# A change to a kernel

A Trainium2 kernel in raw Bass. Each change is traced through the code before it is run; then its result is given, and at the end why.

## The inputs

From the reference program:

~~~python
kernel_name = 'mk_audio_tower_d1_tok_audfeat512_r4_9cf363'
~~~

The reference program's inputs, by name, type and shape:

~~~text
x: float32 [64, 750, 2]
L0_tok_W: float32 [256, 128]
L0_tok_b: float32 [128]
L0_tok_gamma: float32 [128]
L0_tok_beta: float32 [128]
L0_attn_in_proj_w: float32 [384, 128]
L0_attn_in_proj_b: float32 [384]
L0_attn_out_proj_w: float32 [128, 128]
L0_attn_out_proj_b: float32 [128]
L0_attn_t: float32 [8]
L0_ffn_router_w: float32 [16, 128]
L0_ffn_gate_w: float32 [16, 128, 256]
L0_ffn_up_w: float32 [16, 128, 256]
L0_ffn_down_w: float32 [16, 256, 128]
~~~

## The kernel

This version passes the check below. Parts that the changes do not touch are left out, as marked.

~~~python
from contextlib import ExitStack
import numpy as np
import concourse.bass as bass
from concourse import mybir
F32 = mybir.dt.float32
U32 = mybir.dt.uint32
I32 = mybir.dt.int32
ALU = mybir.AluOpType
ACT = mybir.ActivationFunctionType
AX_X = mybir.AxisListType.X
P = 128
B = 64
S = 10
T = S // 2
D = 128
H = 8
DH = D // H
E = 16
F = 256
TOPK = 2
TOK = B * S
CHUNKS = S + 1
WROW = 2 * F + F
MAXB = TOK // P
NOV = (TOK * TOPK - E) // P
BLK = E + 1
ROWS = E * TOK
ROW = D + 3
TAIL = 4
NBUF = 4
FILL = 10
EPS_TOK = 1e-3
EPS_LN = 1e-5
FAR = -1e30
EARLY = 2
C_ID = 0
C_TRI = C_ID + P
C_ONE = C_TRI + P
C_HEAD = C_ONE + P
C_IOTA = C_HEAD + (2 * S - 1) * H
C_EBASE = C_IOTA + E
C_PAR = C_EBASE + E
C_DIST = C_PAR + P
C_THR = C_DIST + T * S
C_BLK = C_THR + MAXB - 1
C_DST = C_BLK + NOV
C_TOK = C_DST + TOPK * T
C_WQKV = C_TOK + T
C_WOUT = C_WQKV + 3 * D
C_WROUTE = C_WOUT + D
C_BQKV = C_WROUTE + E
C_END = C_BQKV + 3
# ... lines 53 to 70 left out
def audio_tower(nc, first, rows_d, gb, t_head, table, toks, expert_w, out):
    with ExitStack() as ctx:
        def sb(name, shape, dt=F32):
            return ctx.enter_context(nc.sbuf_tensor(name, shape, dt))
        def sem(name):
            return ctx.enter_context(nc.semaphore(name))
        ps = ctx.enter_context(nc.psum_tensor("ps", [P, 8, 512], F32))
# ... lines 78 to 113 left out
        x2T = sb("x2T", [P, T, P])
        top = sb("top", [P, T, 8])
        topi = sb("topi", [P, T, 8], U32)
        oh = sb("oh", [P, T, TOPK, E])
# ... lines 118 to 134 left out
        ctl = sb("ctl", [1, 1 + 2 * NOV], I32)
        blank = sb("blank", [P, FILL, ROW])
        xs = sb("xs", [P, NBUF, ROW])
        meta = sb("meta", [P, BLK + NOV, 3])
        xsT = sb("xsT", [P, NBUF, P])
        sg = sb("sg", [P, NBUF, F])
        hid = sb("hid", [P, NBUF, 2, P])
        ys = sb("ys", [P, NBUF, D])
        yi = sb("yi", [P, NBUF], U32)
        yb = sb("yb", [P, T, TOPK, D])
        iota = sb("iota", [P, TOK])
        comb = sb("comb", [P, TAIL, TOK])
        yt = sb("yt", [P, TAIL, D])
        acc = sb("acc", [P, T, D])
        fin = sb("fin", [P, T, D])
        disp = nc.dram_tensor("disp", [ROWS, ROW], F32).ap()
        ybuf = nc.dram_tensor("ybuf", [TOPK * TOK, D], F32).ap()
        in_first = sem("in_first")
        in_rows = sem("in_rows")
        in_ln = sem("in_ln")
        in_head = sem("in_head")
        in_table = sem("in_table")
        in_expert = sem("in_expert")
        zeros_set = sem("zeros_set")
        ones_set = sem("ones_set")
        s_blank = sem("s_blank")
        s_filled = sem("s_filled")
        dv = sem("dv")
        var_ready = sem("var_ready")
        rstd_ready = sem("rstd_ready")
# ... lines 165 to 173 left out
        q_ready = sem("q_ready")
        v_ps = sem("v_ps")
        v_ready = sem("v_ready")
        bias_ready = sem("bias_ready")
        prod_first = sem("prod_first")
# ... lines 179 to 186 left out
        oT_ready = sem("oT_ready")
        a_ps = sem("a_ps")
        eps_set = sem("eps_set")
        ln_ready = sem("ln_ready")
        stats_ready = sem("stats_ready")
        x2_copied = sem("x2_copied")
        x2_ready = sem("x2_ready")
        h2_ready = sem("h2_ready")
        x2T_ps = sem("x2T_ps")
        x2T_ready = sem("x2T_ready")
        lg_ps = sem("lg_ps")
        top_ready = sem("top_ready")
        ed_ready = sem("ed_ready")
        lnw_ready = sem("lnw_ready")
# ... lines 201 to 227 left out
        yb_in = [sem(f"yb_in{n}") for n in range(2)]
        fin_ready = sem("fin_ready")
        s_out = sem("s_out")
        ident = cst[:, C_ID:C_ID + P]
        outW = cst[:, C_WOUT:C_WOUT + D]
        routeW = cst[:, C_WROUTE:C_WROUTE + E]
        KEYS, QUERIES, VALUES = 0, 6, 3
        SCORES = (0, 1, 3, 4, 5)
        HEADS, ROUTE = 2, (6, 7)
        IDLE = 5
        FREED = 2
        QUAD = 32
        FIRST_HALF = 3
        KEY_ORDER = (0, 4, 1, 8, 5, 2, 9, 6, 3, 7)
        SPLIT = EARLY * P
        GATE, ROWS_T, RESULT = (1, 3, 4, 0), 5, (7, 2)
        FIRST_ROWS = (5, 7, 2)
        HALVES = ((0, 3), (3, T))
        SENT_Y = BLK - TAIL
        def products(engine, i, a=0, b=S):
            q = ps[:, QUERIES, i * P:(i + 1) * P] if i < EARLY else qT[:, i * P - SPLIT:(i + 1) * P - SPLIT]
            return engine.tensor_tensor(
                prod[:, i, a * P:b * P].rearrange("p (k r b) -> p k r b", k=b - a, r=2),
                q.rearrange("p (r b) -> p r b", r=2).unsqueeze(1).broadcast_to([P, b - a, 2, B]),
                kT[:, a * B:b * B].rearrange("p (k b) -> p k b", k=b - a).unsqueeze(2)
                .broadcast_to([P, b - a, 2, B]), ALU.mult)
        def count_ps():
            return ps[:, SCORES[0], 2 * P:2 * P + E]
        def weights_ps(i):
            return ps[:, SCORES[i], 0:S * H]
        def twice(t):
            return (xnT[:, 2 * t:2 * t + 2, :, :],
                    ps[:, t, P:2 * P].rearrange("p (r b) -> p r b", r=2).unsqueeze(2).broadcast_to([P, 2, 2, B]))
        def stream_ps(t):
            return ps[:, SCORES[t], 3 * P:3 * P + D]
        OVER_ROWS = 4
        def combined(t):
            return ps[:, (6, 3)[t // 4], (t % 4) * D:(t % 4 + 1) * D]
        block = ctx.enter_context(nc.Block())
        @block.sync
        def _(sp):
            sp.dma_start(xw[:, :], first).then_inc(in_first, 16)
            sp.dma_start(headT[:, :], t_head.partition_broadcast(2)).then_inc(in_head, 16)
            sp.wait_ge(s_blank, 2)
            sp.wait_ge(in_table, 16)
            sp.dma_start(disp.rearrange("(p n r) c -> p n (r c)", p=P, r=FILL),
                         blank[:, :, :].rearrange("p r c -> p (r c)").unsqueeze(1)
                         .broadcast_to([P, ROWS // P // FILL, FILL * ROW])).then_inc(s_filled, 16)
            for g in range(0, E, NBUF):
                sp.dma_start(expW[:, g * WROW:(g + NBUF) * WROW],
                             expert_w[:, g * WROW:(g + NBUF) * WROW]).then_inc(in_expert, 16)
            sp.dma_start(iota[:, :], toks.partition_broadcast(P)).then_inc(in_toks, 16)
            sp.wait_ge(zeros_set, 1)
            sp.dma_start(ybuf.rearrange("(p n) c -> p n c", p=P),
                         zeros[:, :].unsqueeze(1).broadcast_to([P, TOPK * T, D])).then_inc(y_clear, 16)
            sp.wait_ge(s_disp, 16 * T * TOPK)
            for u in range(NBUF):
                sp.dma_start(xs[:, u, :], disp[u * TOK:u * TOK + P, :]).then_inc(xs_in[u], 16)
            with sp.Fori(1, E // NBUF) as g:
                for u in range(NBUF):
                    row = sp.snap((g * NBUF + u) * TOK)
                    sp.wait_ge(xs_used, g * NBUF + (u - NBUF + 1))
                    sp.dma_start(xs[:, u, :], disp[bass.ds(row, P), :]).then_inc(xs_in[u], 16)
            sp.wait_ge(ctl_ready, 1)
            owner = sp.snap(sp.value_load(ctl[0:1, 1:2], min_val=0, max_val=E - 1) * WROW)
            sp.dma_start(expW[:, E * WROW:], expert_w[:, bass.ds(owner, WROW)]).then_inc(in_owner, 16)
            n_over = sp.value_load(ctl[0:1, 0:1], min_val=0, max_val=NOV)
            row = sp.value_load(ctl[0:1, 1 + NOV:2 + NOV], min_val=0, max_val=ROWS // P - 1) * P
            sp.wait_ge(xs_used, E - NBUF + 1)
            sp.dma_start(xs[:, 0, :], disp[bass.ds(row, P), :]).then_inc(xs_in[0], 16)
            for u in range(NBUF):
                sp.wait_ge(y_out[u], 16 * (SENT_Y // NBUF + (u < SENT_Y % NBUF)))
            yv = ybuf.rearrange("(p t j) c -> p t j c", p=P, j=TOPK)
            for n, (a, b) in enumerate(HALVES):
                sp.dma_start(yb[:, a:b, :, :], yv[:, a:b, :, :]).then_inc(yb_in[n], 16)
            with sp.If(n_over > 1):
                with sp.Fori(1, NOV) as i:
                    with sp.If(i < n_over):
                        row = sp.snap(sp.value_load(ctl[0:1, bass.ds(i + (1 + NOV), 1)],
                                                    min_val=0, max_val=ROWS // P - 1) * P)
                        sp.wait_ge(comb_ps, i + (TAIL - 1))
                        sp.dma_start(xs[:, 0, :], disp[bass.ds(row, P), :]).then_inc(xs_over, 16)
                        owner = sp.snap(sp.value_load(ctl[0:1, bass.ds(i + 1, 1)],
                                                      min_val=0, max_val=E - 1) * WROW)
                        sp.dma_start(expW[:, E * WROW:], expert_w[:, bass.ds(owner, WROW)]).then_inc(w_over, 16)
            sp.wait_ge(fin_ready, 1)
            sp.dma_start(out.rearrange("b (t r) d -> r b t d", r=2)[0], fin[0:B, :, :]).then_inc(s_out, 16)
            sp.wait_ge(s_out, 16 * 2)
        @block.gpsimd
        def _(pool):
            nc.gpsimd.memset(blank[:, :, :], 0.0).then_inc(s_blank, 1)
            pool.wait_ge(s_blank, 1)
            nc.gpsimd.memset(blank[:, :, D:ROW], float(4 * TOPK * TOK)).then_inc(s_blank, 1)
            pool.wait_ge(in_table, 16)
            pool.wait_ge(in_ln, 16)
            pool.wait_ge(xn_ready, T)
            nc.gpsimd.tensor_tensor(hb[:, :, :], h[:, :, :], gbo[:, 2, :].unsqueeze(1).broadcast_to([P, T, D]),
                                    ALU.add).then_inc(hb_ready, 1)
            pool.wait_ge(k_ready, 1)
            pool.wait_ge(q_ready, 1)
            for i in range(EARLY, T):
                products(nc.gpsimd, i).then_inc(prod_ready, 1)
            def dispatch(t, j):
                if t == 0 and j == 0:
                    pool.wait_ge(s_filled, 16)
                pool.wait_ge(slot_ready, t + 1)
                pool.wait_ge(weight_ready, TOPK * t + j + 1)
                pool.wait_ge(x2_copied if j else x2_ready, t + 1)
                nc.gpsimd.indirect_dma_start(
                    out=disp, out_offset=bass.IndirectOffsetOnAxis(ap=slot[:, t, j:j + 1], axis=0),
                    in_=pay[:, j, t, :], in_offset=None).then_inc(s_disp, 16)
            for t in range(T):
                for j in range(TOPK):
                    dispatch(t, j)
            def scatter(u, done):
                nc.gpsimd.indirect_dma_start(
                    out=ybuf, out_offset=bass.IndirectOffsetOnAxis(ap=yi[:, u:u + 1], axis=0),
                    in_=ys[:, u, :], in_offset=None, bounds_check=TOPK * TOK - 1,
                    oob_is_err=False).then_inc(done, 16)
            pool.wait_ge(y_clear, 16)
            with pool.Fori(0, SENT_Y // NBUF) as g:
                for u in range(NBUF):
                    pool.wait_ge(y_ready, g * NBUF + (u + 1))
                    pool.sem_inc(y_taken, 1)
                    scatter(u, y_out[u])
            for e in range(SENT_Y // NBUF * NBUF, SENT_Y):
                pool.wait_ge(y_ready, e + 1)
                scatter(e % NBUF, y_out[e % NBUF])
        @block.scalar
        def _(act):
# ... lines 358 to 362 left out
            def inverse_deviation(n, kind, a, b):
                nc.scalar.activation(lnv[:, a:b], mv[:, a:b, 1], ACT.Ln,
                                     bias=eps[:, kind:kind + 1]).then_inc(ln_ready, 1)
                act.wait_ge(ln_ready, n)
                nc.scalar.activation(rstd[:, a:b], lnv[:, a:b], ACT.Exp, scale=-0.5).then_inc(rstd_ready, 1)
            act.wait_ge(eps_set, 2)
            for n in range(4):
                act.wait_ge(var_ready, n + 1)
                inverse_deviation(n + 1, n // 2, *HALVES[n % 2])
            act.wait_ge(in_table, 16)
            for t in range(0, T, 2):
                act.wait_ge(xnT_ps, t + 1)
                nc.scalar.copy(*twice(t)).then_inc(xnT_even, 1)
            nc.scalar.activation(rest[:, :], cst[:, C_TRI:C_TRI + P], ACT.Identity, bias=cst[:, C_ONE:C_ONE + 1],
                                 scale=-1.0).then_inc(rest_ready, 1)
            act.wait_ge(qk_ps, 1)
            nc.scalar.activation(kT[:, :], ps[:, 0:2, :].rearrange("p a b -> p (a b)")[:, 0:TOK],
                                 ACT.Identity, bias=cst[:, C_BQKV + 1:C_BQKV + 2]).then_inc(k_ready, 1)
            act.wait_ge(qk_ps, 2)
            nc.scalar.copy(qT[:, :], ps[:, QUERIES + 1, 0:TOK - SPLIT]).then_inc(q_ready, 1)
            act.wait_ge(v_ps, 1)
            nc.scalar.copy(v[:, :], ps[:, VALUES:VALUES + 3, :].rearrange("p a b -> p (a b)")[:, 0:S * D]
                           ).then_inc(v_ready, 1)
            def exponent(i):
                act.wait_ge(sub_ready, i + 1)
                nc.scalar.activation(weights_ps(i), sc[:, i % 2, :], ACT.Exp).then_inc(exp_ready, 1)
            def take_scores(i):
                act.wait_ge(sT_ps, i + 1)
                nc.scalar.copy(sT[:, i, :], ps[0:S * H, SCORES[i], P:2 * P]).then_inc(sT_ready, 1)
            def take_heads(j):
                act.wait_ge(o_ps, j + 1)
                nc.scalar.activation(oT[:, j, :], ps[:, HEADS, 0:P], ACT.Identity,
                                     bias=cst[:, C_BQKV + 2:C_BQKV + 3]).then_inc(oT_ready, 1)
            def stream_deviation(t):
                act.wait_ge(stats_ready, t + 1)
                inverse_deviation(5 + t, 1, t, t + 1)
            def take_normal_T(t):
                act.wait_ge(x2T_ps, t + 1)
                nc.scalar.copy(x2T[:, t, :], ps[:, ROUTE[t % 2], 0:P]).then_inc(x2T_ready, 1)
            def keep_stream(t):
                nc.scalar.copy(h2[:, t, :], stream_ps(t)).then_inc(h2_ready, 1)
                nc.scalar.copy(pay[:, 1, t, 0:D], pay[:, 0, t, 0:D]).then_inc(x2_copied, 1)
            def weight_sum(t):
                act.wait_ge(top_ready, t + 1)
                nc.scalar.activation(ed[:, t:t + 1], top[:, t, 0:1], ACT.Exp, bias=top[:, t, 1:2],
                                     scale=-1.0).then_inc(ed_ready, 1)
                act.wait_ge(ed_ready, t + 1)
                nc.scalar.activation(lnw[:, t:t + 1], ed[:, t:t + 1], ACT.Ln,
                                     bias=cst[:, C_ONE:C_ONE + 1]).then_inc(lnw_ready, 1)
            def weights(t):
                act.wait_ge(lnw_ready, t + 1)
                nc.scalar.activation(pay[:, 0, t, D + 1:D + 2], lnw[:, t:t + 1], ACT.Exp,
                                     scale=-1.0).then_inc(weight_ready, 1)
                act.wait_ge(weight_ready, TOPK * t + 1)
                nc.scalar.activation(pay[:, 1, t, D + 1:D + 2], ed[:, t:t + 1], ACT.Copy,
                                     scale=pay[:, 0, t, D + 1:D + 2]).then_inc(weight_ready, 1)
            take_scores(0)
            exponent(0)
            take_scores(1)
            take_scores(2)
            exponent(1)
            exponent(2)
            take_heads(0)
            take_scores(3)
            stream_deviation(0)
            take_heads(1)
            exponent(3)
            take_normal_T(0)
            take_scores(4)
            stream_deviation(1)
            keep_stream(0)
            take_heads(2)
            take_normal_T(1)
            exponent(4)
            weight_sum(0)
            stream_deviation(2)
            weights(0)
            keep_stream(1)
            for j in range(3, T):
                take_heads(j)
                take_normal_T(j - 1)
                weight_sum(j - 2)
                stream_deviation(j)
                weights(j - 2)
                keep_stream(j - 1)
            weight_sum(T - 2)
            take_normal_T(T - 1)
            weights(T - 2)
            keep_stream(T - 1)
            weight_sum(T - 1)
            weights(T - 1)
            nc.scalar.activation(actw[:, :], ones[:, 0:1], ACT.Silu)
            def take_rows(b, src, e, bank=ROWS_T):
                act.wait_ge(xsT_ps, e + 1)
                nc.scalar.copy(xsT[:, b, :], ps[:, bank, 0:P]).then_inc(xsT_ready, 1)
                nc.scalar.copy(meta[:, bass.ds(e, 1), :].rearrange("p a c -> p (a c)"),
                               xs[:, src, D:ROW]).then_inc(xs_used, 1)
            def silu(b, e):
                act.wait_ge(g_ps, e + 1)
                nc.scalar.activation(sg[:, b, :], ps[:, GATE[b], 0:F], ACT.Silu).then_inc(sg_ready, 1)
            def take_result(b, n, e):
                act.wait_ge(y_ps, e + 1)
                nc.scalar.copy(yt[:, n, :], ps[:, RESULT[b], 0:D]).then_inc(yt_ready, 1)
            AHEAD = 3
            for e in range(AHEAD):
# ... lines 468 to 474 left out
                if e + AHEAD < BLK:
                    take_rows((e + AHEAD) % NBUF, (e + AHEAD) % NBUF, e + AHEAD)
                if e - 2 >= SENT_Y:
                    take_result(e % 2, e - 2 - SENT_Y, e - 2)
            for e in range(BLK - 2, BLK):
                take_result(e % 2, e - SENT_Y, e)
            n_over = act.value_load(ctl[0:1, 0:1], min_val=0, max_val=NOV)
            with act.If(n_over > 1):
                with act.Fori(1, NOV) as i:
                    with act.If(i < n_over):
                        take_rows(0, 0, i + E, OVER_ROWS)
                        silu(0, i + E)
                        take_result(0, 0, i + E)
            act.wait_ge(fin_ready, 1)
            act.dma_start(out.rearrange("b (t r) d -> r b t d", r=2)[1], fin[B:P, :, :]).then_inc(s_out, 16)
        @block.vector
        def _(dve):
            count = [0]
            def mark(ins):
                count[0] += 1
                ins.then_inc(dv, 1)
                return count[0]
            def need(step):
                dve.wait_ge(dv, step)
            nc.vector.memset(zeros[:, :], 0.0).then_inc(zeros_set, 1)
            nc.vector.memset(ones[:, :], 1.0).then_inc(ones_set, 1)
            nc.vector.memset(eps[:, 0:1], EPS_TOK).then_inc(eps_set, 1)
            nc.vector.memset(eps[:, 1:2], EPS_LN).then_inc(eps_set, 1)
            nc.vector.memset(ctl[:, :], 0).then_inc(hid_ready, 1)
# ... lines 504 to 518 left out
            def scale(n, a, b, centred):
                dve.wait_ge(rstd_ready, n)
                need(centred)
                for t in range(a, b):
                    got = mark(nc.vector.scalar_tensor_tensor(h[:, t, :], pg[:, t, :], rstd[:, t:t + 1],
                                                              gbo[:, 1, :], ALU.mult, ALU.add))
                need(got)
                nc.vector.sem_inc(h_ready, 1)
# ... lines 527 to 533 left out
            def normal(n, a, b):
                dve.wait_ge(rstd_ready, n)
                for t in range(a, b):
                    nc.vector.tensor_scalar(xn[:, t, :], h[:, t, :], mv[:, t, 0:1], rstd[:, t:t + 1],
                                            ALU.subtract, ALU.mult).then_inc(xn_ready, 1)
# ... lines 539 to 550 left out
            need(mark(nc.vector.scalar_tensor_tensor(sig[:, 1, :], sig[:, 0, :], 2.0, sig[:, 0, :],
                                                     ALU.mult, ALU.mult)))
            need(mark(nc.vector.tensor_scalar(sig[:, 2, :], sig[:, 1, :], 1e-37, None, ALU.max)))
            need(mark(nc.vector.reciprocal(sig[:, 3, :], sig[:, 2, :])))
            dve.wait_ge(in_table, 16)
            need(mark(nc.vector.tensor_tensor(
                bias[:, :, :].rearrange("r t (k h) -> r (t k) h", h=H),
                cst[0:2, C_DIST:C_DIST + T * S].unsqueeze(2).broadcast_to([2, T * S, H]),
                sig[:, 3, :].unsqueeze(1).broadcast_to([2, T * S, H]), ALU.mult)))
            nc.vector.tensor_scalar(bias[:, :, :], bias[:, :, :], FAR, None, ALU.max).then_inc(bias_ready, 1)
            nc.vector.tensor_copy(pay[:, :, :, D], cst[:, C_DST:C_TOK].rearrange("p (j t) -> p j t", j=TOPK))
            nc.vector.tensor_copy(pay[:, :, :, D + 2], cst[:, C_TOK:C_WQKV].unsqueeze(1).broadcast_to([P, TOPK, T]))
            dve.wait_ge(qk_ps, 2)
            dve.wait_ge(k_ready, 1)
            for i in range(EARLY):
                for a in range(0, S, S // 2):
                    products(nc.vector, i, a, a + S // 2).then_inc(prod_first, 1)
            def minus_max(i):
                b = i % 2
                dve.wait_ge(scores_ps, i + 1)
                s = ps[:, SCORES[i], 0:S * H].rearrange("p (k h) -> p k h", h=H)
                need(mark(nc.vector.tensor_reduce(mx[:, b, :], s.rearrange("p k h -> p h k"), AX_X, ALU.max)))
                nc.vector.tensor_tensor(
                    sc[:, b, :].rearrange("p (k h) -> p k h", h=H), s,
                    mx[:, b, :].unsqueeze(1).broadcast_to([P, S, H]), ALU.subtract).then_inc(sub_ready, 1)
            def stream_stats(t):
                dve.wait_ge(a_ps, t + 1)
                need(mark(nc.vector.bn_stats(stats[:, t, :], stream_ps(t))))
                nc.vector.bn_aggr(mv[:, t, :], stats[:, t, :]).then_inc(stats_ready, 1)
            def normalised(t):
                dve.wait_ge(rstd_ready, 5 + t)
                nc.vector.tensor_scalar(pay[:, 0, t, 0:D], stream_ps(t), mv[:, t, 0:1], rstd[:, t:t + 1],
                                        ALU.subtract, ALU.mult).then_inc(x2_ready, 1)
            softened = {}
            def soften(i):
                b = i % 2
                dve.wait_ge(exp_ready, i + 1)
                need(mark(nc.vector.tensor_reduce(den[:, b, :], weights_ps(i).rearrange("p (k h) -> p h k", h=H),
                                                  AX_X, ALU.add)))
                need(mark(nc.vector.reciprocal(rden[:, b, :], den[:, b, :])))
                softened[i] = mark(nc.vector.tensor_tensor(
                    weights_ps(i).rearrange("p (k h) -> p k h", h=H),
                    weights_ps(i).rearrange("p (k h) -> p k h", h=H),
                    rden[:, b, :].unsqueeze(1).broadcast_to([P, S, H]), ALU.mult))
            def weigh(i):
                dve.wait_ge(v_ready, 1)
                need(softened[i])
                nc.vector.tensor_tensor(
                    prodv[:, i, :].rearrange("p (n d) -> p n d", d=DH),
                    v[:, :].rearrange("p (n d) -> p n d", d=DH),
                    weights_ps(i).unsqueeze(2).broadcast_to([P, S * H, DH]), ALU.mult).then_inc(pv_dve, 1)
            def route(i):
                dve.wait_ge(lg_ps, i + 1)
                lg = ps[:, ROUTE[i % 2], P:P + E]
                nc.vector.max(top[:, i, :], lg).then_inc(top_ready, 1)
                dve.wait_ge(top_ready, i + 1)
                need(mark(nc.vector.max_index(topi[:, i, :], top[:, i, :], lg)))
                need(mark(nc.vector.tensor_tensor(
                    oh[:, i, :, :], cst[:, C_IOTA:C_IOTA + E].unsqueeze(1).broadcast_to([P, TOPK, E]),
                    topi[:, i, 0:TOPK].unsqueeze(2).broadcast_to([P, TOPK, E]), ALU.is_equal)))
                nc.vector.tensor_tensor(mask[:, i, :], oh[:, i, 0, :], oh[:, i, 1, :], ALU.add).then_inc(mask_ready, 1)
            def place(t):
                dve.wait_ge(rank_ps, t + 1)
                need(mark(nc.vector.tensor_tensor(spick[:, t, :, :], oh[:, t, :, :],
                                                  count_ps().unsqueeze(1).broadcast_to([P, TOPK, E]), ALU.mult)))
                with nc.allow_low_precision(reason="one whole number below 2**24 among zeros"):
                    nc.vector.tensor_reduce(slot[:, t, :], spick[:, t, :, :], AX_X, ALU.add).then_inc(slot_ready, 1)
            minus_max(0)
            soften(0)
            weigh(0)
            minus_max(1)
            minus_max(2)
            soften(1)
            weigh(1)
            stream_stats(0)
            soften(2)
            normalised(0)
            weigh(2)
            minus_max(3)
            stream_stats(1)
            soften(3)
            normalised(1)
            weigh(3)
            route(0)
            minus_max(4)
            stream_stats(2)
            soften(4)
            normalised(2)
            weigh(4)
            place(0)
            route(1)
            stream_stats(3)
            place(1)
            normalised(3)
            route(2)
            place(2)
            stream_stats(4)
            route(3)
            normalised(4)
            place(3)
            route(4)
            place(4)
            dve.wait_ge(cnt_ps, 1)
            cnt = ps[0:1, SCORES[0], 2 * P:2 * P + E]
            need(mark(nc.vector.tensor_tensor(chosen[:, :], cnt, cst[0:1, C_EBASE:C_EBASE + E], ALU.subtract)))
            need(mark(nc.vector.tensor_tensor(ovm[:, :, :], chosen[:, :].unsqueeze(2).broadcast_to([1, E, MAXB - 1]),
                                              cst[0:1, C_THR:C_BLK].unsqueeze(1).broadcast_to([1, E, MAXB - 1]),
                                              ALU.is_gt)))
            need(mark(nc.vector.tensor_reduce(nov[:, :], ovm[:, :, :], AX_X, ALU.add)))
            need(mark(nc.vector.tensor_tensor_scan(novi[:, :], cst[0:1, C_ONE:C_ONE + E], nov[:, :], 0.0,
                                                   ALU.mult, ALU.add)))
            mark(nc.vector.tensor_copy(ctl[0:1, 0:1], novi[0:1, E - 1:E]))
            need(mark(nc.vector.tensor_tensor(
                eom[:, :, :], novi[0:1, :].unsqueeze(1).broadcast_to([1, NOV, E]),
                cst[0:1, C_BLK:C_BLK + NOV].unsqueeze(2).broadcast_to([1, NOV, E]), ALU.is_le)))
            mark(nc.vector.tensor_tensor(eov[:, :, :], eom[:, :, :], nov[0:1, :].unsqueeze(1)
                                         .broadcast_to([1, NOV, E]), ALU.mult))
            need(mark(nc.vector.tensor_reduce(eof[:, :], eom[:, :, :], AX_X, ALU.add)))
            mark(nc.vector.tensor_reduce(eob[:, :], eov[:, :, :], AX_X, ALU.add))
            need(mark(nc.vector.tensor_scalar(eof2[:, :], eof[:, :], float(E - 1), None, ALU.min)))
            mark(nc.vector.tensor_copy(ctl[0:1, 1:1 + NOV], eof2[:, :]))
            need(mark(nc.vector.scalar_tensor_tensor(eor[:, :], eof2[:, :], float(MAXB), cst[0:1, C_BLK:C_BLK + NOV],
                                                     ALU.mult, ALU.add)))
            need(mark(nc.vector.tensor_tensor(eor2[:, :], eor[:, :], eob[:, :], ALU.subtract)))
            need(mark(nc.vector.tensor_scalar(eor[:, :], eor2[:, :], 1.0, float(ROWS // P - 1), ALU.add, ALU.min)))
            need(mark(nc.vector.tensor_copy(ctl[0:1, 1 + NOV:], eor[:, :])))
            nc.vector.sem_inc(ctl_ready, 1)
            def gated(b, e):
                dve.wait_ge(sg_ready, e + 1)
                nc.vector.tensor_tensor(hid[:, b, :, :].rearrange("p c s -> p (c s)"), sg[:, b, :],
                                        ps[:, GATE[b], F:2 * F], ALU.mult).then_inc(hid_ready, 1)
            def result(b, u, e):
                dve.wait_ge(y_ps, e + 1)
                nc.vector.tensor_copy(yi[:, u:u + 1], meta[:, bass.ds(e, 1), 0:1].rearrange("p a c -> p (a c)"))
                nc.vector.tensor_scalar(ys[:, u, :], ps[:, RESULT[b], 0:D],
                                        meta[:, bass.ds(e, 1), 1:2].rearrange("p a c -> p (a c)"), None,
                                        ALU.mult).then_inc(y_ready, 1)
            def spread(n, e):
                dve.wait_ge(xs_used, e + 1)
                dve.wait_ge(in_toks, 16)
                m = meta[:, bass.ds(e, 1), :].rearrange("p a c -> p (a c)")
                nc.vector.tensor_scalar(comb[:, n, :], iota[:, :], m[:, 2:3], m[:, 1:2],
                                        ALU.is_equal, ALU.mult).then_inc(comb_ready, 1)
            def finish(n, e):
                if not isinstance(e, int) or e >= NBUF:
                    dve.wait_ge(y_out[n], (e - n) * (16 // NBUF))
                result(n % 2, n, e)
# ... lines 698 to 714 left out
            with dve.If(n_over > 1):
                with dve.Fori(1, NOV) as i:
                    with dve.If(i < n_over):
                        gated(0, i + E)
                        spread(0, i + E)
                        dve.wait_ge(comb_ps, i + TAIL)
                        nc.vector.tensor_copy(ctl[0:1, 1:2], ctl[0:1, 1:2])
            dve.wait_ge(h2_ready, T)
            for n, (a, b) in enumerate(HALVES):
                dve.wait_ge(yb_in[n], 16)
                need(mark(nc.vector.tensor_tensor(acc[:, a:b, :], h2[:, a:b, :], yb[:, a:b, 0, :], ALU.add)))
                summed = mark(nc.vector.tensor_tensor(acc[:, a:b, :], acc[:, a:b, :], yb[:, a:b, 1, :], ALU.add))
            dve.wait_ge(comb_ps, TAIL)
            need(summed)
            nc.vector.tensor_tensor(fin[:, 0:4, :], acc[:, 0:4, :],
                                    ps[:, 6, :].rearrange("p (t d) -> p t d", t=4), ALU.add)
            nc.vector.tensor_tensor(fin[:, 4, :], acc[:, 4, :], combined(4), ALU.add).then_inc(fin_ready, 1)
        @block.tensor
        def _(pe):
            mm = nc.tensor.matmul
            def keep_clock(n, bank=IDLE):
                for _ in range(n):
                    mm(ps[:, bank, 0:P], zeros[:, :], zeros[:, :], start=True, stop=True)
            pe.wait_ge(zeros_set, 1)
            keep_clock(8)
            pe.wait_ge(in_rows, 16)
            pe.wait_ge(ones_set, 1)
            for t in range(T):
                mm(ps[:, t, 0:D], ones[:, 0:P], rowB[:, 0:D], start=True, stop=False)
            pe.wait_ge(in_first, 16)
            for t in range(T):
                for c in range(2):
                    a = (2 * t + c) * B
                    last = mm(ps[:, t, 0:D], xT[:, a:a + P], tokW[:, c, :], start=False, stop=(c == 1))
                last.then_inc(proj_ps, 1)
            for n, width in enumerate((SPLIT, TOK - SPLIT)):
                mm(ps[:, QUERIES + n, 0:width], rowB[:, D:2 * D], ones[:, 0:width], start=True, stop=False)
            keep_clock(24)
            pe.wait_ge(in_table, 16)
            for t in range(T):
                pe.wait_ge(xn_ready, t + 1)
                nc.tensor.transpose(ps[:, t, P:2 * P], xn[:, t, :], ident).then_inc(xnT_ps, 1)
            def values(k):
                return mm(ps[:, VALUES + k // 4, (k % 4) * D:(k % 4 + 1) * D],
                          xnT[:, k, :, :].rearrange("p r b -> p (r b)"),
                          cst[:, C_WQKV + 2 * D:C_WQKV + 3 * D], start=True, stop=True)
            pe.wait_ge(xnT_even, 3)
            pe.wait_ge(xnT_odd, 2)
            w = cst[:, C_WQKV + D:C_WQKV + 2 * D]
            mm(ps[:, KEYS, :], w, xnT[:, 0:8, 0, :], start=True, stop=True)
            mm(ps[:, KEYS + 1, 0:TOK - 512], w, xnT[:, 8:S, 0, :], start=True, stop=True).then_inc(qk_ps, 1)
            w = cst[:, C_WQKV:C_WQKV + D]
            mm(ps[:, QUERIES, 0:SPLIT], w, xnT[:, 0:2 * EARLY, 0, :], start=False, stop=True)
            mm(ps[:, QUERIES + 1, 0:TOK - SPLIT], w, xnT[:, 2 * EARLY:S, 0, :], start=False,
               stop=True).then_inc(qk_ps, 1)
            for k in range(S):
                last = values(k)
            last.then_inc(v_ps, 1)
            def scores(i, first=0, end=S):
                if first == 0:
                    if i == 0:
                        pe.wait_ge(bias_ready, 1)
                        pe.wait_ge(k_ready, 1)
                    if i == 2:
                        pe.wait_ge(v_ready, 1)
                    for g in range(0, S * H, QUAD):
                        m = min(QUAD, S * H - g)
                        mm(ps[g:g + m, SCORES[i], P:2 * P], bias[:, i, g:g + m], cst[0:2, C_PAR:C_PAR + P],
                           start=True, stop=False)
                    if i >= EARLY:
                        pe.wait_ge(prod_ready, i + 1 - EARLY)
                for n in range(first, end):
                    k = KEY_ORDER[n]
                    if i < EARLY and n in (0, FIRST_HALF):
                        pe.wait_ge(prod_first, 2 * i + (1 if n == 0 else 2))
                    g = k * H // QUAD * QUAD
                    m = min(QUAD, S * H - g)
                    w = C_HEAD + (S - 1) * H - (k * H - g)
                    last = mm(ps[g:g + m, SCORES[i], P:2 * P], cst[:, w:w + m], prod[:, i, k * P:(k + 1) * P],
                              start=False, stop=k in (3, 7, 9))
                if end == S:
                    last.then_inc(sT_ps, 1)
            def scores_T(i):
                pe.wait_ge(sT_ready, i + 1)
                nc.tensor.transpose(ps[:, SCORES[i], 0:S * H], sT[:, i, :],
                                    cst[0:S * H, C_ID:C_ID + S * H]).then_inc(scores_ps, 1)
            def heads_T(i):
                pe.wait_ge(pv_dve, i + 1)
                if i >= 1:
                    pe.wait_ge(oT_ready, i)
                for k in range(S):
                    last = mm(ps[:, HEADS, 0:P], prodv[:, i, k * D:(k + 1) * D], ident,
                              start=(k == 0), stop=(k == S - 1))
                last.then_inc(o_ps, 1)
            def stream(i):
                if i == 0:
                    pe.wait_ge(hb_ready, 1)
                pe.wait_ge(pv_dve, i + 1)
                mm(stream_ps(i), ident, hb[:, i, :], start=True, stop=False)
            def project(i):
                pe.wait_ge(oT_ready, i + 1)
                mm(stream_ps(i), oT[:, i, :], outW, start=False, stop=True).then_inc(a_ps, 1)
            def normal_T(i):
                pe.wait_ge(x2_ready, i + 1)
                nc.tensor.transpose(ps[:, ROUTE[i % 2], 0:P], pay[:, 0, i, 0:D], ident).then_inc(x2T_ps, 1)
            def logits(i):
                pe.wait_ge(x2T_ready, i + 1)
                mm(ps[:, ROUTE[i % 2], P:P + E], x2T[:, i, :], routeW, start=True, stop=True).then_inc(lg_ps, 1)
            def first_rows():
                pe.wait_ge(x2_ready, 1)
                pe.wait_ge(h2_ready, 1)
                mm(count_ps(), cst[:, C_ONE:C_ONE + P], cst[:, C_EBASE:C_EBASE + E], start=True, stop=False,
                   skip_group_check=True)
            def ranks(i):
                pe.wait_ge(mask_ready, i + 1)
                mm(count_ps(), cst[:, C_TRI:C_TRI + P], mask[:, i, :], start=False, stop=True,
                   skip_group_check=True).then_inc(rank_ps, 1)
            def later_rows(i):
                if i == 0:
                    pe.wait_ge(rest_ready, 1)
                pe.wait_ge(slot_ready, i + 1)
                return mm(count_ps(), rest[:, :], mask[:, i, :], start=False, stop=True, skip_group_check=True)
            scores(0)
            scores(1, 0, 3)
            scores_T(0)
            scores(1, 3, S)
            scores(2, 0, 3)
            scores_T(1)
            scores(2, 3, S)
            scores(3, 0, 3)
            scores_T(2)
            stream(0)
            heads_T(0)
            scores(3, 3, 6)
            project(0)
            scores(3, 6, S)
            stream(1)
            scores_T(3)
            heads_T(1)
            scores(4, 0, 4)
            project(1)
            normal_T(0)
            scores(4, 4, S)
            logits(0)
            scores_T(4)
            for j in range(2, T):
                stream(j)
                heads_T(j)
                if j == 3:
                    first_rows()
                if j == 4:
                    later_rows(0)
                if j >= 3:
                    ranks(j - 3)
                project(j)
                normal_T(j - 1)
                logits(j - 1)
            later_rows(1)
            ranks(2)
            keep_clock(4, FREED)
            normal_T(T - 1)
            keep_clock(2, FREED)
            logits(T - 1)
            later_rows(2)
            ranks(3)
            keep_clock(4, FREED)
            later_rows(3)
            ranks(4)
            keep_clock(4, FREED)
            later_rows(4).then_inc(cnt_ps, 1)
            keep_clock(16, FREED)
            pe.wait_ge(h2_ready, T)
            pe.wait_ge(in_expert, 16 * (E // NBUF))
            def rows_T(src, e, landed, count, bank=ROWS_T):
                pe.wait_ge(landed, count)
                nc.tensor.transpose(ps[:, bank, 0:P], xs[:, src, 0:D], ident).then_inc(xsT_ps, 1)
            def gate_up(b, e, w):
                pe.wait_ge(xsT_ready, e + 1)
                for c in range(4):
                    last = mm(ps[:, GATE[b], c * P:(c + 1) * P],
                              expW[:, w * WROW + c * P:w * WROW + (c + 1) * P], xsT[:, b, :], start=True, stop=True)
                last.then_inc(g_ps, 1)
            def down(b, r, e, w):
                pe.wait_ge(hid_ready, e + 2)
                for c in range(2):
                    a = w * WROW + 2 * F + c * D
                    last = mm(ps[:, RESULT[r], 0:D], hid[:, b, c, :], expW[:, a:a + D], start=(c == 0), stop=(c == 1))
                last.then_inc(y_ps, 1)
            def combine(n, made, first=False):
                pe.wait_ge(yt_ready, made)
                pe.wait_ge(comb_ready, made)
                for t in range(T):
                    last = mm(combined(t), comb[:, n, t * P:(t + 1) * P], yt[:, n, :], start=first and t % 4 == 0,
                              stop=True, skip_group_check=True)
                last.then_inc(comb_ps, 1)
            def step(e):
                if e + 3 < BLK:
# ... lines 912 to 928 left out
            for e in range(BLK):
                if e + 2 == E:
                    pe.wait_ge(in_owner, 16)
                step(e)
            for n in range(TAIL - 2, TAIL):
                combine(n, n + 1)
            n_over = pe.value_load(ctl[0:1, 0:1], min_val=0, max_val=NOV)
            with pe.If(n_over > 1):
                with pe.Fori(1, NOV) as i:
                    with pe.If(i < n_over):
# ... lines 939 to 941 left out
                        down(0, 0, i + E, E)
                        combine(0, i + TAIL)
_ARGS = ["first", "rows", "gb", "t_head", "table", "toks", "expert_w"]
def kernel(x, L0_tok_W, L0_tok_b, L0_tok_gamma, L0_tok_beta, L0_attn_in_proj_w, L0_attn_in_proj_b,
# ... lines 946 to 971 left out
    for name in _ARGS:
        v = a(data[name])
        arrays[name + "_dram"] = v
        args.append(nc.dram_tensor(name + "_dram", v.shape, _mybir.dt.from_np(v.dtype), kind="ExternalInput").ap())
    out = nc.dram_tensor("out_dram", (B, S, D), _mybir.dt.float32, kind="ExternalOutput").ap()
# ... lines 977 to 980 left out
~~~

## The check

Each version is built for the chip and then run in the instruction-level simulator with its race detector on. The run must end, and the outputs must be finite and agree with the reference within bounds. A version can fail by a data race, a semaphore race, a deadlock, NaN or inf, wrong values, a read of memory that it has not written, or a refusal by the build. The simulator fills memory that was never written with NaN and refuses most reads of bytes that still belong to an earlier tile.

## Change 1, to the kernel above

~~~diff
--- before.py
+++ after.py
@@ -26,7 +26,7 @@
 BLK = E + 1
 ROWS = E * TOK
 ROW = D + 3
-TAIL = 4
+TAIL = 5
 NBUF = 4
 FILL = 10
 EPS_TOK = 1e-3
@@ -146,7 +146,6 @@
         comb = sb("comb", [P, TAIL, TOK])
         yt = sb("yt", [P, TAIL, D])
         acc = sb("acc", [P, T, D])
-        fin = sb("fin", [P, T, D])
         disp = nc.dram_tensor("disp", [ROWS, ROW], F32).ap()
         ybuf = nc.dram_tensor("ybuf", [TOPK * TOK, D], F32).ap()
         in_first = sem("in_first")
@@ -311,7 +310,7 @@
                                                       min_val=0, max_val=E - 1) * WROW)
                         sp.dma_start(expW[:, E * WROW:], expert_w[:, bass.ds(owner, WROW)]).then_inc(w_over, 16)
             sp.wait_ge(fin_ready, 1)
-            sp.dma_start(out.rearrange("b (t r) d -> r b t d", r=2)[0], fin[0:B, :, :]).then_inc(s_out, 16)
+            sp.dma_start(out.rearrange("b (t r) d -> r b t d", r=2)[0], acc[0:B, :, :]).then_inc(s_out, 16)
             sp.wait_ge(s_out, 16 * 2)
         @block.gpsimd
         def _(pool):
@@ -380,9 +379,10 @@
                                  ACT.Identity, bias=cst[:, C_BQKV + 1:C_BQKV + 2]).then_inc(k_ready, 1)
             act.wait_ge(qk_ps, 2)
             nc.scalar.copy(qT[:, :], ps[:, QUERIES + 1, 0:TOK - SPLIT]).then_inc(q_ready, 1)
-            act.wait_ge(v_ps, 1)
-            nc.scalar.copy(v[:, :], ps[:, VALUES:VALUES + 3, :].rearrange("p a b -> p (a b)")[:, 0:S * D]
-                           ).then_inc(v_ready, 1)
+            def take_values():
+                act.wait_ge(v_ps, 1)
+                nc.scalar.copy(v[:, :], ps[:, VALUES:VALUES + 3, :].rearrange("p a b -> p (a b)")[:, 0:S * D]
+                               ).then_inc(v_ready, 1)
             def exponent(i):
                 act.wait_ge(sub_ready, i + 1)
                 nc.scalar.activation(weights_ps(i), sc[:, i % 2, :], ACT.Exp).then_inc(exp_ready, 1)
@@ -400,7 +400,10 @@
                 act.wait_ge(x2T_ps, t + 1)
                 nc.scalar.copy(x2T[:, t, :], ps[:, ROUTE[t % 2], 0:P]).then_inc(x2T_ready, 1)
             def keep_stream(t):
+                act.wait_ge(a_ps, t + 1)
                 nc.scalar.copy(h2[:, t, :], stream_ps(t)).then_inc(h2_ready, 1)
+            def copy_normal(t):
+                act.wait_ge(x2_ready, t + 1)
                 nc.scalar.copy(pay[:, 1, t, 0:D], pay[:, 0, t, 0:D]).then_inc(x2_copied, 1)
             def weight_sum(t):
                 act.wait_ge(top_ready, t + 1)
@@ -417,40 +420,51 @@
                 nc.scalar.activation(pay[:, 1, t, D + 1:D + 2], ed[:, t:t + 1], ACT.Copy,
                                      scale=pay[:, 0, t, D + 1:D + 2]).then_inc(weight_ready, 1)
             take_scores(0)
+            take_values()
             exponent(0)
             take_scores(1)
             take_scores(2)
             exponent(1)
             exponent(2)
+            take_scores(3)
             take_heads(0)
-            take_scores(3)
             stream_deviation(0)
+            keep_stream(0)
+            take_scores(4)
+            exponent(3)
+            copy_normal(0)
             take_heads(1)
-            exponent(3)
             take_normal_T(0)
-            take_scores(4)
+            exponent(4)
             stream_deviation(1)
-            keep_stream(0)
             take_heads(2)
             take_normal_T(1)
-            exponent(4)
             weight_sum(0)
+            weights(0)
             stream_deviation(2)
-            weights(0)
+            weight_sum(1)
+            take_heads(3)
+            take_normal_T(2)
             keep_stream(1)
-            for j in range(3, T):
-                take_heads(j)
-                take_normal_T(j - 1)
-                weight_sum(j - 2)
-                stream_deviation(j)
-                weights(j - 2)
-                keep_stream(j - 1)
-            weight_sum(T - 2)
-            take_normal_T(T - 1)
-            weights(T - 2)
-            keep_stream(T - 1)
-            weight_sum(T - 1)
-            weights(T - 1)
+            weights(1)
+            copy_normal(1)
+            copy_normal(2)
+            stream_deviation(3)
+            weight_sum(2)
+            copy_normal(3)
+            weights(2)
+            take_heads(4)
+            take_normal_T(3)
+            stream_deviation(4)
+            weight_sum(3)
+            weights(3)
+            take_normal_T(4)
+            keep_stream(2)
+            weight_sum(4)
+            keep_stream(3)
+            keep_stream(4)
+            weights(4)
+            copy_normal(4)
             nc.scalar.activation(actw[:, :], ones[:, 0:1], ACT.Silu)
             def take_rows(b, src, e, bank=ROWS_T):
                 act.wait_ge(xsT_ps, e + 1)
@@ -486,7 +500,7 @@
                         silu(0, i + E)
                         take_result(0, 0, i + E)
             act.wait_ge(fin_ready, 1)
-            act.dma_start(out.rearrange("b (t r) d -> r b t d", r=2)[1], fin[B:P, :, :]).then_inc(s_out, 16)
+            act.dma_start(out.rearrange("b (t r) d -> r b t d", r=2)[1], acc[B:P, :, :]).then_inc(s_out, 16)
         @block.vector
         def _(dve):
             count = [0]
@@ -599,10 +613,11 @@
                     prodv[:, i, :].rearrange("p (n d) -> p n d", d=DH),
                     v[:, :].rearrange("p (n d) -> p n d", d=DH),
                     weights_ps(i).unsqueeze(2).broadcast_to([P, S * H, DH]), ALU.mult).then_inc(pv_dve, 1)
+            def best(i):
+                dve.wait_ge(lg_ps, i + 1)
+                nc.vector.max(top[:, i, :], ps[:, ROUTE[i % 2], P:P + E]).then_inc(top_ready, 1)
             def route(i):
-                dve.wait_ge(lg_ps, i + 1)
                 lg = ps[:, ROUTE[i % 2], P:P + E]
-                nc.vector.max(top[:, i, :], lg).then_inc(top_ready, 1)
                 dve.wait_ge(top_ready, i + 1)
                 need(mark(nc.vector.max_index(topi[:, i, :], top[:, i, :], lg)))
                 need(mark(nc.vector.tensor_tensor(
@@ -621,33 +636,38 @@
             minus_max(1)
             minus_max(2)
             soften(1)
+            soften(2)
             weigh(1)
+            minus_max(3)
             stream_stats(0)
-            soften(2)
+            weigh(2)
             normalised(0)
-            weigh(2)
-            minus_max(3)
+            soften(3)
+            weigh(3)
             stream_stats(1)
-            soften(3)
+            minus_max(4)
+            best(0)
+            route(0)
             normalised(1)
-            weigh(3)
-            route(0)
-            minus_max(4)
+            soften(4)
+            place(0)
             stream_stats(2)
-            soften(4)
+            best(1)
+            weigh(4)
             normalised(2)
-            weigh(4)
-            place(0)
             route(1)
             stream_stats(3)
             place(1)
+            best(2)
             normalised(3)
             route(2)
             place(2)
             stream_stats(4)
+            best(3)
             route(3)
             normalised(4)
             place(3)
+            best(4)
             route(4)
             place(4)
             dve.wait_ge(cnt_ps, 1)
@@ -726,9 +746,9 @@
                 summed = mark(nc.vector.tensor_tensor(acc[:, a:b, :], acc[:, a:b, :], yb[:, a:b, 1, :], ALU.add))
             dve.wait_ge(comb_ps, TAIL)
             need(summed)
-            nc.vector.tensor_tensor(fin[:, 0:4, :], acc[:, 0:4, :],
+            nc.vector.tensor_tensor(acc[:, 0:4, :], acc[:, 0:4, :],
                                     ps[:, 6, :].rearrange("p (t d) -> p t d", t=4), ALU.add)
-            nc.vector.tensor_tensor(fin[:, 4, :], acc[:, 4, :], combined(4), ALU.add).then_inc(fin_ready, 1)
+            nc.vector.tensor_tensor(acc[:, 4, :], acc[:, 4, :], combined(4), ALU.add).then_inc(fin_ready, 1)
         @block.tensor
         def _(pe):
             mm = nc.tensor.matmul
@@ -767,15 +787,12 @@
             mm(ps[:, QUERIES, 0:SPLIT], w, xnT[:, 0:2 * EARLY, 0, :], start=False, stop=True)
             mm(ps[:, QUERIES + 1, 0:TOK - SPLIT], w, xnT[:, 2 * EARLY:S, 0, :], start=False,
                stop=True).then_inc(qk_ps, 1)
-            for k in range(S):
-                last = values(k)
-            last.then_inc(v_ps, 1)
             def scores(i, first=0, end=S):
                 if first == 0:
                     if i == 0:
                         pe.wait_ge(bias_ready, 1)
                         pe.wait_ge(k_ready, 1)
-                    if i == 2:
+                    if i >= 2:
                         pe.wait_ge(v_ready, 1)
                     for g in range(0, S * H, QUAD):
                         m = min(QUAD, S * H - g)
@@ -834,53 +851,65 @@
                     pe.wait_ge(rest_ready, 1)
                 pe.wait_ge(slot_ready, i + 1)
                 return mm(count_ps(), rest[:, :], mask[:, i, :], start=False, stop=True, skip_group_check=True)
-            scores(0)
-            scores(1, 0, 3)
+            for k in range(S // 2):
+                values(k)
+            scores(0, 0, FIRST_HALF)
+            for k in range(S // 2, S):
+                last = values(k)
+            last.then_inc(v_ps, 1)
+            scores(0, FIRST_HALF, S)
+            scores(1, 0, FIRST_HALF)
             scores_T(0)
-            scores(1, 3, S)
-            scores(2, 0, 3)
+            scores(1, FIRST_HALF, S)
+            scores(2, 0, FIRST_HALF)
             scores_T(1)
-            scores(2, 3, S)
-            scores(3, 0, 3)
+            scores(2, FIRST_HALF, S)
+            scores(3, 0, FIRST_HALF)
             scores_T(2)
             stream(0)
+            scores(3, FIRST_HALF, S)
             heads_T(0)
-            scores(3, 3, 6)
+            scores_T(3)
+            scores(4, 0, FIRST_HALF)
             project(0)
-            scores(3, 6, S)
             stream(1)
-            scores_T(3)
+            scores(4, FIRST_HALF, S)
             heads_T(1)
-            scores(4, 0, 4)
+            first_rows()
+            normal_T(0)
+            scores_T(4)
+            stream(2)
             project(1)
-            normal_T(0)
-            scores(4, 4, S)
             logits(0)
-            scores_T(4)
-            for j in range(2, T):
-                stream(j)
-                heads_T(j)
-                if j == 3:
-                    first_rows()
-                if j == 4:
-                    later_rows(0)
-                if j >= 3:
-                    ranks(j - 3)
-                project(j)
-                normal_T(j - 1)
-                logits(j - 1)
+            heads_T(2)
+            stream(3)
+            normal_T(1)
+            ranks(0)
+            project(2)
+            logits(1)
+            heads_T(3)
+            later_rows(0)
+            stream(4)
+            normal_T(2)
+            project(3)
+            ranks(1)
+            logits(2)
+            heads_T(4)
             later_rows(1)
             ranks(2)
-            keep_clock(4, FREED)
-            normal_T(T - 1)
+            normal_T(3)
+            project(4)
+            logits(3)
+            later_rows(2)
             keep_clock(2, FREED)
-            logits(T - 1)
-            later_rows(2)
             ranks(3)
-            keep_clock(4, FREED)
+            normal_T(4)
+            keep_clock(1, FREED)
+            logits(4)
             later_rows(3)
+            keep_clock(3, FREED)
             ranks(4)
-            keep_clock(4, FREED)
+            keep_clock(2, FREED)
             later_rows(4).then_inc(cnt_ps, 1)
             keep_clock(16, FREED)
             pe.wait_ge(h2_ready, T)
~~~

### Trace

1. The diff, in order.
 - `TAIL` 4→5, so `SENT_Y = BLK - TAIL` goes 13→12; `comb` and `yt` get a fifth slot.
 - `fin` is removed; `acc` becomes the source of both output DMAs.
 - The scalar copy of `v` becomes `take_values()`, placed after `take_scores(0)`.
 - `keep_stream` gains an `a_ps` wait; the `pay` copy becomes `copy_normal` with an `x2_ready` wait; the scalar order changes.
 - `best(i)` is split from `route(i)`; the vector order changes.
 - The final adds run in place in `acc`.
 - On PE, `values` is interleaved with `scores(0)`, `scores` waits on `v_ready` for every i>=2, and the stream, heads and rank calls are reordered.

2. Space and the tail constants. `comb` grows by 640*4 = 2560 bytes and `yt` by 512, while `fin` gives back 5*128*4 = 2560. Net growth is 512 bytes per partition. Several allocations are left out, so no total can be formed. With `SENT_Y = 12`, the Pool `Fori(0, 3)` scatters blocks 0..11 and the following Python range is empty. SP waits `y_out[u] >= 16*3` for each u, and three scatters per slot deliver exactly 48. Block 12 now goes to slot 0 of `yt`.

3. Could the earlier first `combine` overwrite a gate bank? `combined(4)` is bank 3, and so is `GATE[1]`, used by block 13. After the loop the slots `TAIL-2` and `TAIL-1` (blocks 15, 16) are combined, so step 16 evidently handles block 14 and step 14 handles block 12. The PE lines of `step` are left out. Since for blocks up to 16 only combines follow the loop, `down(13)` belongs to step 13 or earlier; it waits `hid_ready >= 15`, which follows `gated(13)`, which follows `silu(13)`. Both readers of bank 3 are then done before step 14. Blocks 14, 15, 16 use banks 4, 0, 1.

4. Overflow counts: for i=1, SP waits `comb_ps >= 5`, `combine(0, 6)` waits `yt_ready` and `comb_ready` at 6, and DVE waits `comb_ps >= 6`. Five tail combines plus one make 6.

5. In-place `acc`. `need(summed)` waits the last marked add, whose dv count includes all earlier adds. The two final adds touch slices 0:4 and 4 separately, and `fin_ready` sits on the last, as it did for `fin`. Inputs are one SBUF and one PSUM operand, which is legal.

6. `take_values`. PE writes banks 3,4,5 through `values`, increments `v_ps` after k=9, and only then ends `scores(0)` with `sT_ps` 1. The scalar queue waits `sT_ps` 1 and then `v_ps` 1, so no cycle. The next PE writes to banks 3,4,5 are `scores(2)`, `(3)`, `(4)`, each after `v_ready`. `weigh` waits `v_ready` before reading `v`. `scores(0)` writes bank 0 after `k_ready`, when the key read of banks 0 and 1 is finished. The bank 0 accumulation is interrupted only by matmuls to banks 4 and 5, so its written-bits survive.

7. Attention buffers with parity. `minus_max(2)` reuses `sc[0]` after `soften(0)` saw `exp_ready` 1. `minus_max(3)` follows `soften(1)`, so exponent 1 has read `sc[1]`; `minus_max(4)` follows `soften(2)`. `soften(2)` reuses `den/rden[0]` after `need(softened[0])` in `weigh(0)`; `soften(3)` follows `weigh(1)`, and `soften(4)` follows `weigh(2)`.

8. Stream groups. `stream(i)` opens with start=True and `project(i)` closes. For i=0 the calls between write banks 4, 2, 4, 5; for i=1 they write 5, 2, 0, 6, 5, 3. For i=2: 1, 6, 2, 4, 7, 0. None hits the open bank. Streams 3 and 4 (banks 4, 5) likewise see other banks only. Each `stream(i)` waits `pv_dve` i+1, after the weights in that bank were read.

9. Counting in bank 0. `first_rows` waits `x2_ready` 1 and `h2_ready` 1, so both stream 0 readers are done. Order is ranks 0, later 0, ranks 1, later 1, ranks 2, later 2, ranks 3, later 3, ranks 4, later 4. `later_rows(i)` waits `slot_ready` i+1, after `place(i)` has read, and nothing else writes bank 0 meanwhile. The sums are unchanged.

10. Route banks 6/7. `normal_T(2)` waits `x2_ready` 3; DVE ran `best(0)` and `route(0)` before `normalised(2)`. `normal_T(3)` comes after `route(1)`, `normal_T(4)` after `route(2)`. The scalar reads close through `x2T_ready` before `logits`. `route` still waits `top_ready` i+1, supplied by the preceding `best(i)`.

11. Deadlock walk, first part. Scalar `take_scores(3)` needs `sT_ps` 4, for which PE passes `stream(0)` on `pv_dve` 1. `take_heads(0)` needs `heads_T(0)`, next on PE. `stream_stats(0)` needs `project(0)`, which needs `oT_ready` 1. `keep_stream(0)` gives `h2_ready` 1 before the scalar queue reaches `take_normal_T(0)`, so `first_rows` is served. `stream_stats(1)` needs `project(1)`: `scores_T(4)` has `sT_ready` 5 and `oT_ready` 2 comes from `take_heads(1)`.

12. Middle and last. `take_normal_T(2)` needs PE past `stream(4)`, `pv_dve` 5; DVE reaches `weigh(4)` after `best(1)`, served by `logits(1)`, and `normalised(2)` has its deviation. `copy_normal(3)` needs `normalised(3)`, after `best(2)` on `lg_ps` 3, already possible since x2T 3 was taken. `take_normal_T(4)` needs `normalised(4)`, after `route(3)` on `logits(3)`, and `ranks(3)` on mask 4. All have earlier producers. Counts stay in ascending t.

13. Payload. `copy_normal(t)` waits `x2_ready` t+1 before reading `pay[:,0,t]`; Pool waits `x2_copied` for j=1 and both weight counts. Every `x2_copied` 1..5 is issued.

14. Does `keep_stream(0)` overlap `normalised(0)`? Formerly it came after `take_normal_T(0)`, hence after `x2_ready` 1. Now it waits only `a_ps` 1, directly after `stream_deviation(0)` raises `rstd_ready` 5, on which `normalised(0)` starts. ScalarE and VectorE may read `stream_ps(0)`, bank 0, together. The Trainium skill's PSUM page says even two reads by different engines on one bank and quadrant collide on silicon. No bytes change, so there is no read/write hazard; whether the simulated check counts read against read is not shown. For t=1..4, `keep_stream` follows a `take_normal_T` at least as late, so only t=0 is exposed.

15. Weighing. Data hazards, counts and deadlock close on printed lines, apart from left-out lines such as the `step` bodies. The riskiest new access is `keep_stream(0)` beside `normalised(0)`: no line orders them, but both only read, and the next writer, `first_rows`, waits for both. A bank conflict report (B) is the main alternative; a pass is the likelier forecast.

Verdict before the run: it passes the check (chance of passing: 70 in 100).

### Result

The version failed with a data race.

~~~text
PsumBankConflict: PSUM bank conflict (core 0): DVE READ(ps) and the earlier Activation READ(ps) both use PSUM bank 0, partitions 0-31, and nothing orders them: the earlier instruction is Activation instruction #29 and engine DVE is only synchronized with Activation instructions through #28.
Prior Instruction I-404 : ACT TensorCopy wait:S[a_ps]>=1 out=[dt.float32@h2_set:[[640, 128], [1, 128]]] in=[dt.float32@ps_set+384:[[4096, 128], [1, 128]]]  update:S[h2_ready]++1
Current Instruction I-798 : DVE TensorScalarPtr wait:S[rstd_ready]>=5 out=[dt.float32@pay_set:[[1310, 128], [1, 128]]] in=[dt.float32@ps_set+384:[[4096, 128], [1, 128]], dt.float32@mv_set:[[10, 128], [1, 1]], dt.float32@rstd_set:[[5, 128], [1, 1]]] op0=AluOpType.subtract reverse0=False op1=AluOpType.mult reverse1=False apply_transpose=False is_tensor_scalar_addr=False is_scalar_tensor_tensor=False is_tensor_tensor_scan=False negate_second_output=False  update:S[x2_ready]++1
~~~

## Trying a fix

Step 14 found this pair: I-404 is `keep_stream(0)`, waiting `a_ps` 1, and I-798 is `normalised(0)`, waiting `rstd_ready` 5; both read bank 0. The wait in `keep_stream` should be on `x2_ready`, which keeps the order of calls and already implies `a_ps` through `stream_stats`.

~~~diff
--- before.py
+++ after.py
@@ -401,5 +401,5 @@
                 nc.scalar.copy(x2T[:, t, :], ps[:, ROUTE[t % 2], 0:P]).then_inc(x2T_ready, 1)
             def keep_stream(t):
-                act.wait_ge(a_ps, t + 1)
+                act.wait_ge(x2_ready, t + 1)
                 nc.scalar.copy(h2[:, t, :], stream_ps(t)).then_inc(h2_ready, 1)
             def copy_normal(t):
~~~

The read in `keep_stream(0)` now starts after `normalised(0)` has completed. No deadlock arises: `normalised(0)` needs `rstd_ready` 5, raised just before on the scalar queue, and DVE reaches it through `minus_max(3)` and `weigh(2)`, served by `take_scores(3)`, `exponent(2)` and `take_values`. The other four calls already follow a later `x2_ready`. What remains is a hidden second fault, most likely in the left-out `step` bodies after the change of `TAIL`. Chance of passing: 86 in 100.

The patched version passed the check.

The pass confirms the order in bank 0 and that the left-out `step` bodies hid no failure; a chip was not tried. The patch cures the fault and keeps the new call order. It gives up the overlap of `keep_stream(0)` with `normalised(0)`. "follow a later `x2_ready`" is false for t=4: `take_normal_T(4)` rests on `x2_ready` 5, exactly the count it needs. An `h2_ready` wait in `normalised(0)` alone would also serve.

## Why change 1 failed

In the passing kernel `keep_stream(0)` followed `take_normal_T(0)`, whose `x2T_ps` 1 comes from `normal_T(0)` after `x2_ready` 1. The Trainium skill's PSUM page gives the rule: two engines may not access one bank and quadrant at once, reads included. On silicon, overlapping reads of this kind can end in `PSUM_COLLISION`, status 1004, and in wrong values. This kernel on a chip: not run.

The trace in hindsight. Step 14 found the exact pair and cited the page that condemns it. It then said "No bytes change, so there is no read/write hazard" and left open whether the check counts read against read. Step 15 closed it with "no line orders them, but both only read". It named a bank conflict report as the main alternative, yet rated it the less likely outcome because no byte is written.

The check names a race detector and states no exception for reads. The printed waits were enough to forecast a failure, since neither read waits on anything that follows the other.

Pointing to `first_rows` as the next writer was beside the point, since its waits order PE after both reads but not the reads against each other. The claim that t=1..4 are covered by a `take_normal_T` at least as late holds, and the patched version needed its new wait for t=0 alone. The bank lists of step 8 and the parity orders of step 7 recount correctly.

To carry over. When a wait is weakened or a PSUM access is moved, check every other engine's access to that bank and quadrant for an order, by one wait or a chain of waits, reads against reads included. Two engines' reads there with no such order are a fault, not a harmless overlap.
